# A change to a kernel

A Trainium2 kernel in Tile for eight cores. Each change is traced through the code before it is run; then its result is given, and at the end why.

## The reference

~~~python
import numpy as np
import jax
import jax.numpy as jnp
def _softmax(x, axis=-1):
    return jax.nn.softmax(x, axis=axis)
def _gelu(x):
    return jax.nn.gelu(x, approximate=True)
def _silu(x):
    return jax.nn.silu(x)
def _sigmoid(x):
    return jax.nn.sigmoid(x)
def _layernorm(x, axis=-1, eps=1e-05):
    m = jnp.mean(x, axis=axis, keepdims=True)
    v = jnp.var(x, axis=axis, keepdims=True)
    return (x - m) / jnp.sqrt(v + eps)
def _scatter_add(tgt, idx, src, axis=0):
    return tgt.at[idx].add(src)
def _segment_sum(src, seg, n):
    return jax.ops.segment_sum(src, seg, n)
kernel_name = 'mk_prb_d1_jaxref_r8_bf320b'
def setup_float32(seed: int=0):
    np.random.seed(seed)
    _w = jnp.asarray
    def _L0_attn_setup():
        import jax, jax.numpy as jnp
        import numpy as np
        B, S, D, H = (2, 256, 256, 16)
        HD = D // H
        NEG = jnp.float32(-1000000000.0)
        key = jax.random.key(0)
        ks = jax.random.split(key, 6)
        slopes = np.array([2 ** (-8.0 * (i + 1) / H) for i in range(H)], dtype=np.float32)
        return {'hidden_states': jax.random.normal(ks[0], (B, S, D), jnp.float32), 'qkv_w': jax.random.normal(ks[1], (3 * D, D), jnp.float32) * (1.0 / np.sqrt(D)), 'qkv_b': jax.random.normal(ks[2], (3 * D,), jnp.float32) * 0.01, 'out_w': jax.random.normal(ks[3], (D, D), jnp.float32) * (1.0 / np.sqrt(D)), 'out_b': jax.random.normal(ks[4], (D,), jnp.float32) * 0.01, 'alibi_slopes': jnp.asarray(slopes)}
    _L0_attn_in = _L0_attn_setup()
    def _L0_ffn_setup():
        import jax, jax.numpy as jnp
        import numpy as np
        B, S, H = (1, 128, 256)
        F = 128
        E = 16
        K = 2
        NS = 1
        ROUTE_SCALE = 1.0
        key = jax.random.key(0)
        ks = jax.random.split(key, 8)
        def w(k, shape, fan_in):
            return jax.random.normal(k, shape, jnp.float32) * fan_in ** (-0.5)
        return {'hidden_states': jax.random.normal(ks[0], (B, S, H), jnp.float32), 'gate_w': w(ks[1], (H, E), H), 'expert_bias': jnp.zeros((E,), jnp.float32), 'shared_gate_w': w(ks[2], (H, F * NS), H), 'shared_up_w': w(ks[3], (H, F * NS), H), 'shared_down_w': w(ks[4], (F * NS, H), F * NS), 'experts_gate_up': w(ks[5], (E, H, 2 * F), H), 'experts_down': w(ks[6], (E, F, H), F)}
    _L0_ffn_in = _L0_ffn_setup()
    _d = {'L0_attn_hidden_states': _L0_attn_in['hidden_states'], 'L0_attn_qkv_w': _L0_attn_in['qkv_w'], 'L0_attn_qkv_b': _L0_attn_in['qkv_b'], 'L0_attn_out_w': _L0_attn_in['out_w'], 'L0_attn_out_b': _L0_attn_in['out_b'], 'L0_attn_alibi_slopes': _L0_attn_in['alibi_slopes'], 'L0_ffn_gate_w': _L0_ffn_in['gate_w'], 'L0_ffn_expert_bias': _L0_ffn_in['expert_bias'], 'L0_ffn_shared_gate_w': _L0_ffn_in['shared_gate_w'], 'L0_ffn_shared_up_w': _L0_ffn_in['shared_up_w'], 'L0_ffn_shared_down_w': _L0_ffn_in['shared_down_w'], 'L0_ffn_experts_gate_up': _L0_ffn_in['experts_gate_up'], 'L0_ffn_experts_down': _L0_ffn_in['experts_down']}
    _x0 = _d['L0_attn_hidden_states']
    _d['L0_attn_hidden_states'] = jax.random.normal(jax.random.fold_in(jax.random.key(0), 1), (2, 1024, 256), dtype=_x0.dtype)
    del _x0
    return _d
def reference_float32(L0_attn_hidden_states, L0_attn_qkv_w, L0_attn_qkv_b, L0_attn_out_w, L0_attn_out_b, L0_attn_alibi_slopes, L0_ffn_gate_w, L0_ffn_expert_bias, L0_ffn_shared_gate_w, L0_ffn_shared_up_w, L0_ffn_shared_down_w, L0_ffn_experts_gate_up, L0_ffn_experts_down):
    def _L0_attn_ref(hidden_states, qkv_w, qkv_b, out_w, out_b, alibi_slopes):
        import jax, jax.numpy as jnp
        import numpy as np
        B, S, D, H = (2, 256, 256, 16)
        HD = D // H
        NEG = jnp.float32(-1000000000.0)
        b, s, d = hidden_states.shape
        qkv = hidden_states @ qkv_w.T + qkv_b
        q, k, v = jnp.split(qkv, 3, axis=-1)
        q = q.reshape(b, s, H, HD)
        k = k.reshape(b, s, H, HD)
        v = v.reshape(b, s, H, HD)
        scale = 1.0 / np.sqrt(HD)
        scores = jnp.einsum('bqhd,bkhd->bhqk', q, k) * scale
        pos = jnp.arange(s)
        rel = (pos[None, :] - pos[:, None]).astype(jnp.float32)
        bias = alibi_slopes[:, None, None] * rel
        causal = pos[None, :] <= pos[:, None]
        scores = jnp.where(causal[None, None], scores + bias[None], NEG)
        attn = jax.nn.softmax(scores, axis=-1)
        out = jnp.einsum('bhqk,bkhd->bqhd', attn, v).reshape(b, s, d)
        out = out @ out_w.T + out_b
        return out
    def _L0_ffn_ref(hidden_states, gate_w, expert_bias, shared_gate_w, shared_up_w, shared_down_w, experts_gate_up, experts_down):
        import jax, jax.numpy as jnp
        import numpy as np
        B, S, H = (1, 128, 256)
        F = 128
        E = 16
        K = 2
        NS = 1
        ROUTE_SCALE = 1.0
        b, s, h = hidden_states.shape
        x = hidden_states.reshape(-1, h)
        T = x.shape[0]
        router_logits = (x @ gate_w).astype(jnp.float32)
        scores = jax.nn.sigmoid(router_logits)
        _, selected = jax.lax.top_k(scores + expert_bias[None, :], K)
        top_scores = jnp.take_along_axis(scores, selected, axis=1)
        top_scores = top_scores / (top_scores.sum(-1, keepdims=True) + 1e-20)
        top_scores = top_scores * ROUTE_SCALE
        shared = jax.nn.silu(x @ shared_gate_w) * (x @ shared_up_w) @ shared_down_w
        comb = jnp.zeros((T, E), jnp.float32).at[jnp.arange(T)[:, None], selected].add(top_scores)
        routed = jnp.zeros_like(x)
        for e in range(E):
            gu = x @ experts_gate_up[e]
            g, u = jnp.split(gu, 2, axis=-1)
            routed = routed + comb[:, e:e + 1] * (jax.nn.silu(g) * u @ experts_down[e])
        return (shared + routed).reshape(b, s, h)
    x = L0_attn_hidden_states
    xn = _layernorm(x, axis=-1)
    x = x + _L0_attn_ref(xn, L0_attn_qkv_w, L0_attn_qkv_b, L0_attn_out_w, L0_attn_out_b, L0_attn_alibi_slopes) + _L0_ffn_ref(xn, L0_ffn_gate_w, L0_ffn_expert_bias, L0_ffn_shared_gate_w, L0_ffn_shared_up_w, L0_ffn_shared_down_w, L0_ffn_experts_gate_up, L0_ffn_experts_down)
    return x
_drawn_inputs = setup_float32
def setup_float32(seed=0):
    import zlib
    import numpy as np
    out = dict(_drawn_inputs(seed))
    spreads = {'L0_ffn_expert_bias': (0.0, 0.1)}
    factors = {'L0_attn_qkv_b': 5.958, 'L0_attn_out_b': 7.617}
    for name, (base, spread) in spreads.items():
        noise = np.random.default_rng([zlib.crc32(name.encode()), seed]).standard_normal(out[name].shape)
        drawn = base * np.exp(spread * noise) if base else spread * noise
        out[name] = jnp.asarray(drawn.astype(out[name].dtype))
    for name, factor in factors.items():
        out[name] = (out[name] * factor).astype(out[name].dtype)
    return out
def setup_inputs():
    return {k: jnp.asarray(v).astype(jnp.bfloat16) for k, v in setup_float32(0).items()}
def reference(**inputs):
    out = reference_float32(**{k: v.astype(jnp.float32) for k, v in inputs.items()})
    return jax.tree.map(lambda v: v.astype(jnp.bfloat16), out)
~~~

## The kernel

This version passes the check below.

~~~python
import numpy as np
import ml_dtypes
import concourse.bass as bass
from concourse import mybir
from concourse.replica_groups import (
    CoreAddress,
    get_dma_mask_from_physical,
    logical_to_physical_core_id,
)
BF = mybir.dt.bfloat16
F32 = mybir.dt.float32
U32 = mybir.dt.uint32
ALU = mybir.AluOpType
ACTF = mybir.ActivationFunctionType
ENG = mybir.EngineType
S, D, NE, FF = 1024, 256, 16, 128
GROUP = [list(range(8))]
def input_shard_spec():
    return {"L0_attn_hidden_states": ("core_a", None, None)}
def _tables():
    ident = np.eye(128, dtype=np.float32)
    k, q = np.mgrid[0:128, 0:128]
    mask = np.where(k > q, -1e30, 0.0).astype(np.float32)
    t = np.arange(S)
    pos = np.zeros((128, 2, S), np.float32)
    for g in range(4):
        pos[32 * g + 16, 1] = (t // 128) * 128
        pos[32 * g + 17, 1] = t % 128
        pos[32 * g + 18, 0] = -((t // 128) * 128)
        pos[32 * g + 19, 0] = -(t % 128)
    bf = ml_dtypes.bfloat16
    return np.concatenate([ident, mask], axis=1).astype(bf), pos.astype(bf)
class _Buf:
    def __init__(self, pool, make):
        self.pool, self.make, self.users, self.slot, self.t = pool, make, [], None, None
class _Task:
    pass
class Sched:
    COUNT = {"w": 2, "sc": 2, "av": 1}
    LAT = {"PE": 200, "ACT": 150, "DVE": 130, "POOL": 110, None: 0}
    def __init__(self):
        self.tasks = []
    def buf(self, pool, make):
        return _Buf(pool, make)
    def add(self, eng, dur, fn, deps, prio, at=0, acq=(), use=(), mode="f", after=()):
        t = _Task()
        t.alts = eng if isinstance(eng, dict) else {eng: dur}
        t.multi = isinstance(eng, dict)
        t.fn, t.deps, t.prio, t.at, t.acq, t.mode = fn, list(deps), prio, at, list(acq), mode
        t.after = list(after)
        t.start = t.end = t.eng = None
        t.idx = len(self.tasks)
        for b in list(acq) + list(use):
            b.users.append(t)
        self.tasks.append(t)
        return t
    def run(self, free, warm):
        slots = {p: [None] * n for p, n in self.COUNT.items()}
        free = dict(free)
        pemode = "f"
        todo = list(self.tasks)
        done = []
        def slot_time(pool, need):
            times = []
            for i, b in enumerate(slots[pool]):
                if b is None:
                    times.append((0, i))
                elif all(u.end is not None for u in b.users):
                    times.append((max(u.end + self.LAT[u.eng] for u in b.users), i))
            times.sort()
            return times[:need] if len(times) >= need else None
        while todo:
            cands = []
            for t in todo:
                if any(d.end is None for d in t.deps + t.after):
                    continue
                st = None
                base = t.at
                ok = True
                if t.acq:
                    st = slot_time(t.acq[0].pool, len(t.acq))
                    if st is None:
                        ok = False
                    else:
                        base = max(base, st[-1][0])
                if not ok:
                    continue
                best = None
                for e, d in t.alts.items():
                    r = base
                    for x in t.deps:
                        same = x.eng == e and e == "PE"
                        r = max(r, x.end + (0 if same else self.LAT[x.eng]))
                    s = max(r, free[e]) if e else r
                    if e == "PE" and t.mode != pemode:
                        d = d + 109
                    if best is None or s + d < best[0] + best[1]:
                        best = (s, d, e)
                cands.append((best, t, st))
            assert cands, [t.idx for t in todo]
            s0 = min(c[0][0] for c in cands)
            eng = next(c[0][2] for c in cands if c[0][0] == s0)
            pick = min((c for c in cands if c[0][2] == eng and c[0][0] <= s0 + (120 if eng else 0)), key=lambda c: (c[1].prio, c[1].idx))
            (s, d, e), t, st = pick
            t.start, t.end, t.eng = s, s + d, e
            if e:
                free[e] = s + d
            if e == "PE":
                pemode = t.mode
            if t.acq:
                for (_, i), b in zip(st, t.acq):
                    slots[b.pool][i] = b
                    b.slot = i
            todo.remove(t)
            done.append(t)
        self.order = sorted((t for t in done if t.fn), key=lambda t: (t.start, t.idx))
        first_down = min((t.start for t in done if getattr(t, "down", False)), default=10**9)
        pe_end = None
        for t in self.order:
            if t.eng == "PE":
                if pe_end is not None and t.start < first_down:
                    gap = t.start - pe_end
                    if gap > 420:
                        warm(int((gap - 130) // 290))
                pe_end = t.end
            for b in t.acq:
                b.t = b.make(f"{b.pool}{b.slot}")
            t.fn(t.eng) if t.multi else t.fn()
def kernel(tc, ins, outs):
    nc = tc.nc
    full = {k: v[tuple(slice(None) for _ in v.shape)] for k, v in ins.items()}
    x = full["L0_attn_hidden_states"][0]
    out = outs[0]
    qkv_w, qkv_b = full["L0_attn_qkv_w"], full["L0_attn_qkv_b"]
    out_w, out_b = full["L0_attn_out_w"], full["L0_attn_out_b"]
    slopes = full["L0_attn_alibi_slopes"]
    gate_w, ebias = full["L0_ffn_gate_w"], full["L0_ffn_expert_bias"]
    sg_w, su_w, sd_w = (full["L0_ffn_shared_gate_w"], full["L0_ffn_shared_up_w"], full["L0_ffn_shared_down_w"])
    e_gu, e_dn = full["L0_ffn_experts_gate_up"], full["L0_ffn_experts_down"]
    np_const, np_pos = _tables()
    d_const = nc.inline_tensor(np_const, name="tbl_const")
    d_pos = nc.inline_tensor(np_pos, name="tbl_pos")
    d_comb = nc.dram_tensor("comb_bounce", [2, NE, 128], BF)
    with (
        tc.sbuf_pool(name="cst", bufs=1) as cst,
        tc.sbuf_pool(name="wk", bufs=4) as wk,
        tc.sbuf_pool(name="wb", bufs=17) as wb,
        tc.sbuf_pool(name="sm", bufs=8) as sm,
        tc.psum_pool(name="pss", bufs=1) as pss,
        tc.psum_pool(name="psw", bufs=1) as psw,
        tc.psum_pool(name="psa", bufs=1) as psa,
    ):
        def T(shape, dt, name):
            return cst.tile(shape, dt, name=name)
        pid_p = nc.gpsimd.partition_id()
        pid_t = nc.tensor.partition_id()
        ip, bt = pid_p % 4, (pid_t // 4) * 4
        junk = T([128, 512], BF, "junk")
        xt = T([128, 8, D], BF, "xt")
        wn = T([64, 3, D], BF, "wn")
        const = T([128, 256], BF, "const")
        pos = T([128, 2, S], BF, "pos")
        R = T([4, 2, 4, 32], BF, "R")
        slp = T([4, 4], BF, "slp")
        vb = T([128, 64], BF, "vb")
        won = T([128, 2, D], BF, "won")
        gw = T([128, 2, NE], BF, "gw")
        eb = T([128, NE], BF, "eb")
        ob = T([128, D], BF, "ob")
        wgu = [T([128, 2, 2, D], BF, f"wgu{k}") for k in range(8)]
        wd = [T([128, 4, D], BF, f"wd{k}") for k in range(4)]
        wsh = T([128, 2, 2, FF], BF, "wsh")
        wsd = T([128, D], BF, "wsd")
        nc.vector.memset(junk[:], 0.0)
        nc.vector.memset(R[:], 0.0)
        xr = x.rearrange("(kb p) h -> p kb h", p=128)
        nc.sync.dma_start(out=xt[:, 0:2, :], in_=xr[:, 0:2, :])
        nc.scalar.dma_start(out=xt[:, 2:4, :], in_=xr[:, 2:4, :])
        nc.sync.dma_start(out=xt[:, 4:6, :], in_=xr[:, 4:6, :])
        nc.scalar.dma_start(out=const[:], in_=d_const[:, :])
        nc.scalar.dma_start(out=xt[:, 6:8, :], in_=xr[:, 6:8, :])
        nc.gpsimd.dma_start(
            out=wn[:],
            in_=qkv_w.rearrange("(s r o) h -> r o s h", s=3, r=4)[bass.ds(ip, 1)].rearrange("u o s h -> (u o) s h"),
        )
        nc.gpsimd.dma_start(
            out=vb[:],
            in_=qkv_b[512:768].rearrange("(r n) -> r n", r=4)[bass.ds(ip, 1)].broadcast_to([128, 64]),
        )
        nc.sync.dma_start(out=R[:, 0, :, 0:16], in_=qkv_b[0:256].rearrange("(hg g d) -> hg g d", g=4, d=16))
        nc.sync.dma_start(out=R[:, 1, :, 0:16], in_=qkv_b[256:512].rearrange("(hg g d) -> hg g d", g=4, d=16))
        nc.sync.dma_start(out=slp[:], in_=slopes[:].rearrange("(hg g) -> hg g", g=4))
        nc.sync.dma_start(out=pos[:, :, 0:512], in_=d_pos[:, :, 0:512])
        nc.sync.dma_start(out=pos[:, :, 512:1024], in_=d_pos[:, :, 512:1024])
        nc.sync.dma_start(out=gw[:], in_=gate_w.rearrange("(p c) e -> p c e", c=2))
        nc.sync.dma_start(out=eb[:], in_=ebias[:].rearrange("(o n) -> o n", o=1).broadcast_to([128, NE]))
        nc.sync.dma_start(out=ob[:], in_=out_b[:].rearrange("(o n) -> o n", o=1).broadcast_to([128, D]))
        nc.sync.dma_start(out=wsh[:, :, 0, :], in_=sg_w.rearrange("(p c) f -> p c f", c=2))
        nc.sync.dma_start(out=wsh[:, :, 1, :], in_=su_w.rearrange("(p c) f -> p c f", c=2))
        gur = e_gu.rearrange("e (p c) f -> p e c f", c=2)
        dnr = e_dn.rearrange("e p f -> p e f")
        for k in range(8):
            nc.sync.dma_start(out=wgu[k][:], in_=gur[:, 2 * k : 2 * k + 2, :, :])
            if k == 2:
                nc.sync.dma_start(out=won[:], in_=out_w.rearrange("(t p) h -> p t h", p=128))
                nc.sync.dma_start(out=wsd[:], in_=sd_w[:, :])
            if k >= 4:
                nc.sync.dma_start(out=wd[k - 4][:], in_=dnr[:, 4 * k - 16 : 4 * k - 12, :])
        ident = const[:, 0:128]
        mask = const[:, 128:256]
        wqk = T([128, 2, 2, 4, 32], BF, "wqk")
        wvT = T([128, 2, 64], BF, "wvT")
        va = T([128, 8, 4, 17], BF, "va")
        ones = T([128, 128], BF, "ones")
        iota = T([128, NE], F32, "iota")
        epst = T([128, 1], F32, "epst")
        snd = [T([128, 8, 64], BF, f"snd{t}") for t in range(2)]
        rcv = [T([128, 8, 64], BF, f"rcv{t}") for t in range(2)]
        mhalf = T([128, 8], F32, "mhalf")
        dume = T([128, 1], F32, "dume")
        ve = T([128, 8], F32, "ve")
        nc.vector.memset(wqk[:], 0.0)
        nc.vector.memset(va[:, :, :, 16:17], 1.0)
        nc.vector.memset(ones[:], 1.0)
        nc.vector.memset(mhalf[:], -0.5)
        nc.vector.memset(epst[:], 1e-5)
        nc.vector.memset(dume[:], 0.0)
        for t in range(2):
            nc.vector.memset(snd[t][:], 0.0)
        nc.gpsimd.iota(iota[:], pattern=[[1, NE]], base=0, channel_multiplier=0, allow_small_or_imprecise_dtypes=True)
        pid_v = nc.vector.partition_id()
        iv, bv = pid_v % 4, (pid_v // 4) * 4
        mv = T([128, 8, 2], F32, "mv")
        rs = T([128, 8], F32, "rs")
        xn = T([128, 8, D], BF, "xn")
        xnT = T([128, 2, S], BF, "xnT")
        QK = T([128, 2, S], BF, "QK")
        xq = T([128, 2, 2, 128], BF, "xq")
        xo = T([128, 2, D], BF, "xo")
        xob = T([128, 2, D], F32, "xob")
        coli = T([128, 2], F32, "coli")
        combB = T([128, 2, NE, 128], BF, "combB")
        woT = T([128, 2, D], BF, "woT")
        po = psa.tile([128, 2, 256], F32, name="po")
        gath = T([128, 2, 8, D], BF, "gath")
        lraw = T([128, 3, NE], F32, "lraw")
        xoT = T([128, 2, 256], BF, "xoT")
        cm = T([128, 2, NE], BF, "rcm")
        nm = T([128, 2], F32, "nm")
        hr = T([128, 2], F32, "hr")
        rsc = T([128, 2, NE], F32, "rsc")
        sb = T([128, 2, NE], F32, "rsb")
        m8 = T([128, 2, 8], F32, "m8")
        i8 = T([128, 2, 8], U32, "i8")
        f8 = T([128, 2, 2], F32, "f8")
        o0 = T([128, 2, NE], F32, "o0")
        o1 = T([128, 2, NE], F32, "o1")
        dn = T([128, 2], F32, "dn")
        cT = T([16, 2, 128], BF, "cT")
        sch = Sched()
        add = sch.add
        PE, ACT, DVE, POOL = "PE", "ACT", "DVE", "POOL"
        def slot(pool, shape, dt, name):
            return sch.buf(pool, lambda tag: pools[pool].tile(shape, dt, name=name, tag=tag))
        pools = {"w": psw, "sc": pss}
        def warm(n):
            for _ in range(n):
                nc.tensor.matmul(po[:].rearrange("p t f -> p (t f)"), junk[:, 0:128], junk[:], start=True, stop=True, skip_group_check=True)
        sts = {}
        def bn(k):
            def f():
                sts[k] = sm.tile([128, 6], F32, name="st", tag="st")
                nc.vector.bn_stats(sts[k][:], xt[:, k, :])
            return f
        xarr = [11137, 11137, 11500, 11500, 12050, 12050, 12700, 12700]
        bnt = [add(DVE, 335, bn(k), [], k, at=xarr[k]) for k in range(8)]
        agt = [add(DVE, 75, (lambda k=k: nc.vector.bn_aggr(mv[:, k, :], sts[k][:])), [bnt[k]], k + 1.5) for k in range(8)]
        sqA = add(ACT, 190, lambda: nc.scalar.activation(rs[:, 0:4], mv[:, 0:4, 1], ACTF.Sqrt, bias=epst[:]), agt[:4], 0)
        tab = add(ACT, 1377, lambda: nc.scalar.activation(dume[:], dume[:], ACTF.Exp), [sqA], 0)
        rcA = add(DVE, 94, lambda: nc.vector.reciprocal(rs[:, 0:4], rs[:, 0:4]), [sqA], 0)
        def rsB():
            nc.gpsimd.tensor_scalar(ve[:, 4:8], mv[:, 4:8, 1], 1e-5, None, ALU.add)
            nc.gpsimd.tensor_tensor(rs[:, 4:8], ve[:, 4:8], mhalf[:, 4:8], ALU.pow)
        rB = add(POOL, 1300, rsB, agt[4:], 0)
        rr = [rcA] * 4 + [rB] * 4
        apt = [
            add(DVE, 256, (lambda k=k: nc.vector.tensor_scalar(xn[:, k, :], xt[:, k, :], mv[:, k, 0:1], rs[:, k : k + 1], ALU.subtract, ALU.mult)), [rr[k]], 1 + k // 4 * 14)
            for k in range(8)
        ]
        bw = slot("w", [128, 2, 3, 64], BF, "pw")
        def wT():
            for c in range(2):
                for s in range(3):
                    nc.tensor.transpose(bw.t[:, c, s, :], wn[:, s, bass.ds(c, 128, step=2)], ident[0:64, 0:64])
        def wE():
            nc.scalar.mul(wqk[:, :, 0, :, 0:16], bw.t[:, :, 0, :].rearrange("p c (g d) -> p c g d", d=16), 0.25)
            nc.scalar.copy(wqk[:, :, 1, :, 0:16], bw.t[:, :, 1, :].rearrange("p c (g d) -> p c g d", d=16))
            nc.scalar.copy(wvT[:], bw.t[:, :, 2, :])
        wTt = add(PE, 285, wT, [], 0, at=13900, acq=[bw])
        wEt = add(ACT, 474, wE, [wTt], 0, use=[bw])
        def colp():
            nc.gpsimd.tensor_scalar(R[:, 0, :, 0:16], R[:, 0, :, 0:16], 0.25, None, ALU.mult)
            for r in (0, 1):
                nc.gpsimd.tensor_copy(R[:, 0, :, 16 + r], slp[:])
                nc.gpsimd.tensor_copy(R[:, 1, :, 18 + r], slp[:])
        cp = add(POOL, 836, colp, [], 0, at=13200)
        bc = slot("w", [128, 2, 4], BF, "pc")
        def colT():
            for r in range(2):
                nc.tensor.transpose(bc.t[:, r, :], R[:, r].rearrange("p g d -> p (g d)"), ident[0:4, 0:4])
        ct = add(PE, 120, colT, [cp], 5, acq=[bc])
        colt = add(DVE, 67, lambda: nc.vector.tensor_copy(coli[:], bc.t[:, :, bass.ds(iv, 1)].rearrange("p r o -> p (r o)")), [ct], 3, use=[bc])
        xT = {}
        for h in range(2):
            for c in range(2):
                bt_ = slot("w", [128, 512], BF, "pt")
                def tr(h=h, c=c, b=bt_):
                    for j in range(4):
                        nc.tensor.transpose(b.t[:, 128 * j : 128 * j + 128], xn[:, 4 * h + j, bass.ds(c, 128, step=2)], ident)
                def ev(eng, h=h, c=c, b=bt_):
                    (nc.vector.tensor_copy if eng == DVE else nc.scalar.copy)(xnT[:, c, 512 * h : 512 * h + 512], b.t[:])
                t0 = add(PE, 224, tr, apt[4 * h : 4 * h + 4], 2 + h * 14, acq=[bt_])
                xT[h, c] = add({DVE: 331, ACT: 478}, None, ev, [t0], 2 + h * 14, use=[bt_])
        kt, qt, vt = {}, {}, {}
        for h in range(2):
            tok = slice(512 * h, 512 * h + 512)
            pr = 3 + 14 * h
            if h == 0:
                bk = slot("sc", [128, 2, 512], F32, "pk")
            else:
                bk = slot("w", [128, 512], F32, "pk")
            bq = slot("w", [128, 512], F32, "pq")
            bv_ = slot("w", [128, 4, 64], F32, "pv")
            def kview(bk=bk, h=h):
                return bk.t[:, 1, :] if h == 0 else bk.t[:]
            def kp(kview=kview, tok=tok):
                nc.tensor.matmul(kview(), ident, pos[:, 1, tok], start=True, stop=False)
            def km(kview=kview, tok=tok):
                for c in range(2):
                    nc.tensor.matmul(kview(), wqk[:, c, 1].rearrange("p g d -> p (g d)"), xnT[:, c, tok], start=False, stop=(c == 1))
            def ke(eng, kview=kview, tok=tok):
                if eng == ACT:
                    nc.scalar.activation(QK[:, 1, tok], kview(), ACTF.Identity, bias=coli[:, 1:2])
                else:
                    nc.vector.tensor_scalar(QK[:, 1, tok], kview(), coli[:, 1:2], None, ALU.add)
            def qm(bq=bq, tok=tok):
                for c in range(2):
                    nc.tensor.matmul(bq.t[:], wqk[:, c, 0].rearrange("p g d -> p (g d)"), xnT[:, c, tok], start=(c == 0), stop=(c == 1))
            def qe(bq=bq, tok=tok):
                nc.vector.scalar_tensor_tensor(QK[:, 0, tok], bq.t[:], coli[:, 0:1], pos[:, 0, tok], ALU.add, ALU.add)
            def vm(bv_=bv_, h=h):
                for j in range(4):
                    for c in range(2):
                        nc.tensor.matmul(bv_.t[:, j, :], xnT[:, c, 512 * h + 128 * j : 512 * h + 128 * j + 128], wvT[:, c, :], start=(c == 0), stop=(c == 1))
            def vec(bv_=bv_, h=h):
                nc.vector.tensor_add(
                    va[:, 4 * h : 4 * h + 4, :, 0:16],
                    bv_.t[:].rearrange("p k (g d) -> p k g d", d=16),
                    vb[:].rearrange("p (g d) -> p g d", d=16).unsqueeze(1).broadcast_to([128, 4, 4, 16]),
                )
            xs = [xT[h, 0], xT[h, 1]]
            k0 = add(PE, 263, kp, [], pr, at=15000 if h == 0 else 16500, acq=[bk], after=xs if h else [apt[3]])
            k1 = add(PE, 526, km, [k0, wEt] + xs, pr, use=[bk])
            kt[h] = add({ACT: 571, DVE: 663}, None, ke, [k1, colt], pr, use=[bk])
            q1 = add(PE, 526, qm, xs + [wEt], pr + 0.1, acq=[bq])
            qt[h] = add(DVE, 663, qe, [q1, colt], pr, use=[bq], at=16500)
            v1 = add(PE, 280, vm, xs + [wEt], pr + 0.5, acq=[bv_])
            vt[h] = add(DVE, 335, vec, [v1], pr + 0.6, use=[bv_])
        oq = [
            add(DVE, 135, (lambda t=t: nc.vector.tensor_copy(xq[:, :, t, :], xnT[:, :, 512 * t : 512 * t + 512].rearrange("p c (i q) -> p c i q", i=4)[:, :, bass.ds(iv, 1), :].rearrange("p c o q -> p c (o q)"))),
                [xT[t, 0], xT[t, 1]], 3.5 + 14 * t)
            for t in range(2)
        ]
        ox = add(POOL, 550, lambda: nc.gpsimd.tensor_copy(xo[:], xt[:].rearrange("p (t i) h -> p t i h", t=2)[:, :, bass.ds(ip, 1), :].rearrange("p t o h -> p (t o) h")), [], 1, at=13200)
        xb = add(POOL, 1105, lambda: nc.gpsimd.tensor_add(xob[:], xo[:], ob[:].unsqueeze(1).broadcast_to([128, 2, D])), [ox], 30, at=17000)
        bx = slot("w", [128, 2, 2, 128], BF, "pxo")
        def xoTr():
            for c in range(2):
                for tt in range(2):
                    nc.tensor.transpose(bx.t[:, c, tt, :], xo[:, tt, bass.ds(c, 128, step=2)], ident)
        def xoE(eng):
            (nc.vector.tensor_copy if eng == DVE else nc.scalar.copy)(xoT[:], bx.t[:].rearrange("p c t q -> p c (t q)"))
        r0 = add(PE, 224, xoTr, [ox], 10, acq=[bx])
        r1 = add({DVE: 331, ACT: 478}, None, xoE, [r0], 10, use=[bx])
        bl = slot("w", [128, 3, NE], F32, "pl")
        def plm():
            for tt in range(2):
                for c in range(2):
                    nc.tensor.matmul(bl.t[:, tt, :], xoT[:, c, 128 * tt : 128 * tt + 128], gw[:, c, :], start=(c == 0), stop=(c == 1))
            for c in range(2):
                nc.tensor.matmul(bl.t[:, 2, :], ones[:], gw[:, c, :], start=(c == 0), stop=(c == 1))
        r2 = add(PE, 170, plm, [r1], 10, acq=[bl], at=17500)
        r3 = add(DVE, 115, lambda: nc.vector.tensor_copy(lraw[:], bl.t[:]), [r2], 10, use=[bl])
        def ra():
            nc.vector.tensor_scalar(nm[:], mv[:].rearrange("p (t i) s -> p t i s", t=2)[:, :, bass.ds(iv, 1), 0].rearrange("p t o -> p (t o)"), -1.0, None, ALU.mult)
            nc.vector.tensor_scalar(hr[:], rs[:].rearrange("p (t i) -> p t i", t=2)[:, :, bass.ds(iv, 1)].rearrange("p t o -> p (t o)"), 0.5, None, ALU.mult)
        def rb():
            for tt in range(2):
                nc.vector.scalar_tensor_tensor(rsc[:, tt, :], lraw[:, 2, :], nm[:, tt : tt + 1], lraw[:, tt, :], ALU.mult, ALU.add)
        def rc_():
            for tt in range(2):
                nc.scalar.activation(rsc[:, tt, :], rsc[:, tt, :], ACTF.Tanh, scale=hr[:, tt : tt + 1])
        def each(f):
            return lambda: [f(tt) for tt in range(2)]
        P = 15
        c = add(DVE, 140, ra, [rB, rcA] + agt, P)
        c = add(DVE, 292, rb, [c, r3], P)
        c = add(ACT, 400, rc_, [c], P)
        c = add(DVE, 85, lambda: nc.vector.tensor_scalar(rsc[:], rsc[:], 0.5, 0.5, ALU.mult, ALU.add), [c], P)
        c = add(DVE, 102, lambda: nc.vector.tensor_add(sb[:], rsc[:], eb[:].unsqueeze(1).broadcast_to([128, 2, NE])), [c], P)
        c = add(DVE, 170, each(lambda tt: nc.vector.max(m8[:, tt, :], sb[:, tt, :])), [c], P)
        c = add(DVE, 170, each(lambda tt: nc.vector.max_index(i8[:, tt, :], m8[:, tt, :], sb[:, tt, :])), [c], P)
        c = add(DVE, 71, lambda: nc.vector.tensor_copy(f8[:], i8[:, :, 0:2]), [c], P)
        def oneh(tt):
            nc.vector.scalar_tensor_tensor(o0[:, tt, :], iota[:], f8[:, tt, 0:1], rsc[:, tt, :], ALU.is_equal, ALU.mult)
            nc.vector.scalar_tensor_tensor(o1[:, tt, :], iota[:], f8[:, tt, 1:2], rsc[:, tt, :], ALU.is_equal, ALU.mult)
        c = add(DVE, 584, each(oneh), [c], P)
        c = add(DVE, 170, each(lambda tt: nc.vector.scalar_tensor_tensor(o0[:, tt, :], o0[:, tt, :], 1.0, o1[:, tt, :], ALU.mult, ALU.add, accum_out=dn[:, tt : tt + 1])), [c], P)
        c = add(DVE, 70, lambda: nc.vector.tensor_scalar(dn[:], dn[:], 1e-20, 2.0, ALU.add, ALU.mult), [c], P)
        c = add(DVE, 81, lambda: nc.vector.reciprocal(dn[:], dn[:]), [c], P)
        c = add(DVE, 276, each(lambda tt: nc.vector.tensor_scalar(cm[:, tt, :], o0[:, tt, :], dn[:, tt : tt + 1], None, ALU.mult)), [c], P)
        bm = slot("w", [16, 2, 128], BF, "pcm")
        c = add(PE, 120, each(lambda tt: nc.tensor.transpose(bm.t[:, tt, :], cm[:, tt, :], ident)), [c], P, acq=[bm])
        def cTe():
            nc.vector.tensor_copy(cT[:], bm.t[:])
            nc.sync.dma_start(out=d_comb[:, :, :].rearrange("t e q -> e t q"), in_=cT[:])
            for t in range(2):
                nc.sync.dma_start(
                    out=combB[:, t].rearrange("p e q -> p (e q)"),
                    in_=d_comb[t].rearrange("(o e) q -> o (e q)", o=1).broadcast_to([128, 2048]),
                )
        c = add(DVE, 198, cTe, [c], P, use=[bm])
        comb = [add(None, 5600 + 1600 * t, None, [c], P) for t in range(2)]
        bs = {}
        WARR = [17700 + 800 * k for k in range(8)]
        def expert(k, t, prio):
            shared = k == 8
            bg = slot("w", [128, 2, 2, 128], F32, "pg")
            def mm():
                if shared:
                    for w in range(2):
                        for c in range(2):
                            nc.tensor.matmul(bg.t[:, :, w, :], wsh[:, c, w, :], xq[:, c], start=(c == 0), stop=(c == 1))
                else:
                    for j in range(2):
                        for w in range(2):
                            for c in range(2):
                                nc.tensor.matmul(bg.t[:, j, w, :], wgu[k][:, j, c, 128 * w : 128 * w + 128], xq[:, c, t, :], start=(c == 0), stop=(c == 1))
            def th():
                bs["t", k, t] = wk.tile([128, 2, 128], F32, name="t", tag="t")
                nc.scalar.activation(bs["t", k, t][:], bg.t[:, :, 0, :], ACTF.Tanh, scale=0.5)
            def fa():
                bs["a", k, t] = wk.tile([128, 2, 128], BF, name="a", tag="a")
                nc.vector.scalar_tensor_tensor(bs["a", k, t][:], bs["t", k, t][:], 1.0, bg.t[:, :, 0, :], ALU.add, ALU.mult)
            def fb():
                bs[k, t] = wb.tile([128, 2, 128], BF, name="b", tag="b")
                if shared:
                    nc.vector.scalar_tensor_tensor(bs[k, t][:], bs["a", k, t][:], 0.5, bg.t[:, :, 1, :], ALU.mult, ALU.mult)
                else:
                    nc.vector.tensor_mul(bs[k, t][:], bs["a", k, t][:], bg.t[:, :, 1, :])
            def fh():
                h = wb.tile([128, 2, 128], BF, name="h", tag="h")
                nc.gpsimd.tensor_mul(h[:], bs[k, t][:], combB[:, t, 2 * k : 2 * k + 2, :])
                bs[k, t] = h
            p0 = add(PE, 528, mm, [oq[t]] if not shared else oq, prio, acq=[bg], at=16500 if shared else WARR[k])
            p1 = add(ACT, 264, th, [p0], prio - 2, use=[bg])
            p2 = add(DVE, 335, fa, [p1], prio - 2, use=[bg])
            p3 = add(DVE, 335, fb, [p2], prio - 2, use=[bg])
            if not shared:
                p3 = add(POOL, 625, fh, [p3, comb[t]], prio)
            return p3
        state = {"po": True}
        def down(k, t, prio, dep):
            def f():
                for j in range(2):
                    if k == 8:
                        tt, rw = j, wsd[:]
                    else:
                        tt, rw = t, wd[k // 2][:, 2 * (k % 2) + j, :]
                    nc.tensor.matmul(po[:, tt, :], bs[k, t][:, j, :], rw, start=state["po"], stop=False, skip_group_check=True)
                    state["po"] = False
            d = add(PE, 262, f, [dep], prio, at=25000 + 800 * (k // 2))
            d.down = True
            return d
        dA, dB = [], []
        order = [(k, 0) for k in range(8)] + [(8, 0)] + [(k, 1) for k in range(8)]
        for n, (k, t) in enumerate(order):
            e = expert(k, t, 22 + 2.0 * n)
            d = down(k, t, 40 + 1.5 * n, e)
            if k == 8 or t == 0:
                dA.append(d)
            if k == 8 or t == 1:
                dB.append(d)
        bo = slot("w", [128, 2, 2, 128], BF, "pwo")
        def woT_():
            for c in range(2):
                for t in range(2):
                    nc.tensor.transpose(bo.t[:, c, t, :], won[:, t, 128 * c : 128 * c + 128], ident)
        def woE(eng):
            (nc.vector.tensor_copy if eng == DVE else nc.scalar.copy)(woT[:], bo.t[:].rearrange("p c t o -> p c (t o)"))
        w0 = add(PE, 224, woT_, [], 35, acq=[bo], at=27000)
        w1 = add({DVE: 331, ACT: 478}, None, woE, [w0], 35, use=[bo])
        half_units = [
            [[(0, 0, 512)], [(1, 0, 384), (3, 384, 128)], [(2, 0, 256)]],
            [[(kb, 0, 512)] for kb in range(5)] + [[(5, 0, 384), (7, 384, 128)], [(6, 0, 256)]],
        ]
        groups = [(h, u) for h in range(2) for u in half_units[h]]
        ng = len(groups)
        Ps = {}
        bav = [sch.buf("av", lambda tag: psa.tile([128, 4, 4, 17], F32, name="av", tag=tag)) for _ in range(2)]
        fin = {}
        avs = {0: [], 1: []}
        for m, (h, pieces) in enumerate(groups):
            prio = 4 + 4.5 * m
            sc = [slot("sc", [128, 2, 512], F32, "sc") for _ in range(2)]
            width = sum(n for _, _, n in pieces)
            def fs(sc=sc, h=h, pieces=pieces):
                seen = set()
                for kb, off, n in pieces:
                    if kb >= 4 * h:
                        for hp in range(2):
                            for hh in range(2):
                                nc.tensor.matmul(sc[hp].t[:, hh, off : off + 128], ident, mask, start=(hp, hh) not in seen, stop=False, skip_group_check=True)
                                seen.add((hp, hh))
                q1 = 512 * h + 512
                for kb, off, n in pieces:
                    for hp in range(2):
                        for hh in range(2):
                            lo, hi = 32 * (2 * hp + hh), 32 * (2 * hp + hh) + 32
                            nc.tensor.matmul(sc[hp].t[:, hh, off : off + n], QK[lo:hi, 1, 128 * kb : 128 * kb + 128], QK[lo:hi, 0, q1 - n : q1],
                                             start=(hp, hh) not in seen, stop=True, tile_position=(lo, 0), skip_group_check=True)
                            seen.add((hp, hh))
            nd = sum(kb >= 4 * h for kb, _, _ in pieces)
            qk = [kt[h], qt[h], kt[0]]
            s0 = add(PE, 264 * nd + 109 + width // 2 + 10, fs, qk, prio, acq=sc, mode="r")
            for hp in range(2):
                def fe(m=m, hp=hp, sc=sc, width=width):
                    Ps[m, hp] = wk.tile([128, 2, 512], BF, name="P", tag="P")
                    nc.scalar.activation(Ps[m, hp][:, :, 0:width], sc[hp].t[:, :, 0:width], ACTF.Exp)
                e0 = add(ACT, 51 + int(width / 0.6), fe, [s0, tab], prio + 0.1 * hp - 3, use=[sc[hp]])
                def fv(m=m, hp=hp, h=h, pieces=pieces, begin=(hp == 0 and (m == 0 or groups[m - 1][0] != h))):
                    av = bav[h].t
                    for kb, off, n in pieces:
                        for qi in range(4 - n // 128, 4):
                            c0 = off + 128 * qi - (512 - n)
                            for hh in range(2):
                                g = 2 * hp + hh
                                nc.tensor.matmul(av[:, qi, g, :], Ps[m, hp][:, hh, c0 : c0 + 128], va[:, kb, g, :],
                                                 start=begin, stop=(kb == 4 * h + qi), skip_group_check=True)
                                begin = False
                isf = hp == 0 and (m == 0 or groups[m - 1][0] != h)
                prev = avs[h][-1:]
                v0 = add(PE, width // 128 * 50, fv, [e0, vt[h], vt[0]] + prev, prio + 5, acq=[bav[h]] if isf else [], use=[] if isf else [bav[h]])
                avs[h].append(v0)
        rcs = {}
        outs_t = []
        for h in range(2):
            def n0(h=h):
                rcs[h] = sm.tile([128, 16], F32, name="rc", tag="rc")
                nc.vector.reciprocal(rcs[h][:].rearrange("p (t g) -> p t g", g=4), bav[h].t[:, :, :, 16])
            def n1(h=h):
                nc.vector.tensor_mul(
                    snd[h][:, bass.ds(bv, 4), :].rearrange("p t (g d) -> p (t g) d", d=16),
                    bav[h].t[:, :, :, 0:16].rearrange("p t g d -> p (t g) d"),
                    rcs[h][:].unsqueeze(2).broadcast_to([128, 16, 16]),
                )
            def ex(t=h):
                with tc.collective(replica_groups=GROUP, shared_outs=[rcv[t][:]], sems=1) as cc:
                    cc.remote_dma_broadcast_einops(rcv[t][:], snd[t][:], remote_sem=cc.sems[0], rearrange="R p S f -> S p R f")
                    cc.wait_inc(cc.sems[0], 16, acquire=[rcv[t][:]])
            a0 = add(DVE, 165, n0, avs[h][-1:], 0, use=[bav[h]])
            a1 = add(DVE, 335, n1, [a0], 0, use=[bav[h]])
            a2 = add(POOL, 100, ex, [a1], 0)
            a3 = add(None, 2000, None, [a2], 0)
            bp = slot("w", [128, 2, 128], BF, "pa")
            def op0(t=h, b=bp):
                for c in range(2):
                    nc.tensor.transpose(b.t[:, c, :], rcv[t][:, bass.ds(bt + 2 * c, 2), :].rearrange("p i f -> p (i f)"), ident)
            ats = {}
            def op1(eng, t=h, b=bp, ats=ats):
                ats[t] = wk.tile([128, 2, 128], BF, name="at", tag="at")
                (nc.vector.tensor_copy if eng == DVE else nc.scalar.copy)(ats[t][:], b.t[:])
            def op2(t=h, ats=ats):
                for c in range(2):
                    nc.tensor.matmul(po[:, t, :], ats[t][:, c, :], woT[:, c, :], start=False, stop=(t == 1 and c == 1), skip_group_check=True)
            pp = 55 if h == 0 else 100
            b0 = add(PE, 132, op0, [a3], pp, acq=[bp])
            b1 = add({DVE: 198, ACT: 264}, None, op1, [b0], pp, use=[bp])
            b2 = add(PE, 262, op2, [b1, w1] + (dA if h == 0 else dB), pp)
            outs_t.append(add(DVE, 335, (lambda t=h: nc.vector.tensor_add(gath[:, t, 0, :], po[:, t, :], xob[:, t, :])), [b2, xb], pp))
        with tc.manual_schedule(engines={ENG.PE, ENG.DVE, ENG.Activation, ENG.Pool}):
            nc.scalar.activation(dume[:], dume[:], ACTF.Sqrt)
            warm(11)
            sch.run({PE: 14000, ACT: 12460, DVE: 10400, POOL: 11750}, warm)
        with tc.collective(replica_groups=GROUP, shared_outs=[gath[:]], sems=2) as cc:
            for arm in tc.SwitchCoreId([ENG.Pool, ENG.SP], n=128):
                r = arm.logical % 8
                base = arm.logical - r
                to_phys = logical_to_physical_core_id(base, arm.node_id_4)
                to = CoreAddress.from_physical(to_phys)
                def dmask(q):
                    return get_dma_mask_from_physical(logical_to_physical_core_id(base + q, arm.node_id_4), to_phys)
                if r == 0:
                    cc.wait_entry_barrier(synchronizes=[gath[:]])
                    tot = sum(bin(dmask(q)).count("1") for q in range(1, 8))
                    for tt in range(2):
                        cc.wait_inc(cc.sems[tt], tot, acquire=[gath[:, tt]])
                        for b in range(2):
                            nc.sync.dma_start(
                                out=out[b, 512 * tt : 512 * tt + 512, :].rearrange("(i p) h -> p i h", p=128),
                                in_=gath[:, tt, 4 * b : 4 * b + 4, :],
                            )
                else:
                    for tt in range(2):
                        cc.remote_dma(gath[:, tt, r, :], gath[:, tt, 0, :], remote_sem=cc.sems[tt], pid=to.pnc, routing_id=to.rid, dma_engine_mask=dmask(r))
~~~

## The check

Each version is built for the chip and then run in the instruction-level simulator with its race detector on. The run must end, and the outputs must be finite and agree with the reference within bounds. A version can fail by a data race, a semaphore race, a deadlock, NaN or inf, wrong values, a read of memory that it has not written, or a refusal by the build. The simulator fills memory that was never written with NaN and refuses most reads of bytes that still belong to an earlier tile. Tile gives a tile its slot at its first write; tiles of one tag take their slots in the order in which the code first writes them, while other ready work may be reordered; a deadlock over slots is found when the kernel is built.

## Change 1, to the kernel above

~~~diff
--- before.py
+++ after.py
@@ -20,7 +20,7 @@
 def _tables():
     ident = np.eye(128, dtype=np.float32)
     k, q = np.mgrid[0:128, 0:128]
-    mask = np.where(k > q, -1e30, 0.0).astype(np.float32)
+    mask = np.where(k > q, 0.0, 3e38).astype(np.float32)
     t = np.arange(S)
     pos = np.zeros((128, 2, S), np.float32)
     for g in range(4):
@@ -49,6 +49,7 @@
         t.fn, t.deps, t.prio, t.at, t.acq, t.mode = fn, list(deps), prio, at, list(acq), mode
         t.after = list(after)
         t.start = t.end = t.eng = None
+        t.coll = False
         t.idx = len(self.tasks)
         for b in list(acq) + list(use):
             b.users.append(t)
@@ -114,6 +115,9 @@
             todo.remove(t)
             done.append(t)
         self.order = sorted((t for t in done if t.fn), key=lambda t: (t.start, t.idx))
+        cut = max(i for i, t in enumerate(self.order) if t.coll) + 1
+        self.rest = self.order[cut:]
+        self.order = self.order[:cut]
         first_down = min((t.start for t in done if getattr(t, "down", False)), default=10**9)
         pe_end = None
         for t in self.order:
@@ -123,9 +127,14 @@
                     if gap > 420:
                         warm(int((gap - 130) // 290))
                 pe_end = t.end
-            for b in t.acq:
-                b.t = b.make(f"{b.pool}{b.slot}")
-            t.fn(t.eng) if t.multi else t.fn()
+            self.emit(t)
+    def finish(self):
+        for t in self.rest:
+            self.emit(t)
+    def emit(self, t):
+        for b in t.acq:
+            b.t = b.make(f"{b.pool}{b.slot}")
+        t.fn(t.eng) if t.multi else t.fn()
 def kernel(tc, ins, outs):
     nc = tc.nc
     full = {k: v[tuple(slice(None) for _ in v.shape)] for k, v in ins.items()}
@@ -242,7 +251,9 @@
         combB = T([128, 2, NE, 128], BF, "combB")
         woT = T([128, 2, D], BF, "woT")
         po = psa.tile([128, 2, 256], F32, name="po")
-        gath = T([128, 2, 8, D], BF, "gath")
+        resA = T([128, D], BF, "resA")
+        gathA = T([128, 8, D], BF, "gathA")
+        gath = T([128, 8, D], BF, "gath")
         lraw = T([128, 3, NE], F32, "lraw")
         xoT = T([128, 2, 256], BF, "xoT")
         cm = T([128, 2, NE], BF, "rcm")
@@ -335,14 +346,14 @@
                 return bk.t[:, 1, :] if h == 0 else bk.t[:]
             def kp(kview=kview, tok=tok):
                 nc.tensor.matmul(kview(), ident, pos[:, 1, tok], start=True, stop=False)
-            def km(kview=kview, tok=tok):
+            def km(kview=kview, tok=tok, h=h):
                 for c in range(2):
-                    nc.tensor.matmul(kview(), wqk[:, c, 1].rearrange("p g d -> p (g d)"), xnT[:, c, tok], start=False, stop=(c == 1))
-            def ke(eng, kview=kview, tok=tok):
-                if eng == ACT:
+                    nc.tensor.matmul(kview(), wqk[:, c, 1].rearrange("p g d -> p (g d)"), xnT[:, c, tok], start=(h == 1 and c == 0), stop=(c == 1))
+            def ke(kview=kview, tok=tok, h=h):
+                if h == 0:
                     nc.scalar.activation(QK[:, 1, tok], kview(), ACTF.Identity, bias=coli[:, 1:2])
                 else:
-                    nc.vector.tensor_scalar(QK[:, 1, tok], kview(), coli[:, 1:2], None, ALU.add)
+                    nc.vector.scalar_tensor_tensor(QK[:, 1, tok], kview(), coli[:, 1:2], pos[:, 1, tok], ALU.add, ALU.add)
             def qm(bq=bq, tok=tok):
                 for c in range(2):
                     nc.tensor.matmul(bq.t[:], wqk[:, c, 0].rearrange("p g d -> p (g d)"), xnT[:, c, tok], start=(c == 0), stop=(c == 1))
@@ -359,9 +370,13 @@
                     vb[:].rearrange("p (g d) -> p g d", d=16).unsqueeze(1).broadcast_to([128, 4, 4, 16]),
                 )
             xs = [xT[h, 0], xT[h, 1]]
-            k0 = add(PE, 263, kp, [], pr, at=15000 if h == 0 else 16500, acq=[bk], after=xs if h else [apt[3]])
-            k1 = add(PE, 526, km, [k0, wEt] + xs, pr, use=[bk])
-            kt[h] = add({ACT: 571, DVE: 663}, None, ke, [k1, colt], pr, use=[bk])
+            if h == 0:
+                k0 = add(PE, 263, kp, [], pr, at=15000, acq=[bk], after=[apt[3]])
+                k1 = add(PE, 526, km, [k0, wEt] + xs, pr, use=[bk])
+                kt[h] = add(ACT, 571, ke, [k1, colt], pr, use=[bk])
+            else:
+                k1 = add(PE, 526, km, [wEt] + xs, pr, acq=[bk])
+                kt[h] = add(DVE, 663, ke, [k1, colt], pr, use=[bk])
             q1 = add(PE, 526, qm, xs + [wEt], pr + 0.1, acq=[bq])
             qt[h] = add(DVE, 663, qe, [q1, colt], pr, use=[bq], at=16500)
             v1 = add(PE, 280, vm, xs + [wEt], pr + 0.5, acq=[bv_])
@@ -516,12 +531,6 @@
             width = sum(n for _, _, n in pieces)
             def fs(sc=sc, h=h, pieces=pieces):
                 seen = set()
-                for kb, off, n in pieces:
-                    if kb >= 4 * h:
-                        for hp in range(2):
-                            for hh in range(2):
-                                nc.tensor.matmul(sc[hp].t[:, hh, off : off + 128], ident, mask, start=(hp, hh) not in seen, stop=False, skip_group_check=True)
-                                seen.add((hp, hh))
                 q1 = 512 * h + 512
                 for kb, off, n in pieces:
                     for hp in range(2):
@@ -530,14 +539,20 @@
                             nc.tensor.matmul(sc[hp].t[:, hh, off : off + n], QK[lo:hi, 1, 128 * kb : 128 * kb + 128], QK[lo:hi, 0, q1 - n : q1],
                                              start=(hp, hh) not in seen, stop=True, tile_position=(lo, 0), skip_group_check=True)
                             seen.add((hp, hh))
-            nd = sum(kb >= 4 * h for kb, _, _ in pieces)
             qk = [kt[h], qt[h], kt[0]]
-            s0 = add(PE, 264 * nd + 109 + width // 2 + 10, fs, qk, prio, acq=sc, mode="r")
+            s0 = add(PE, 109 + width // 2 + 10, fs, qk, prio, acq=sc, mode="r")
             for hp in range(2):
                 def fe(m=m, hp=hp, sc=sc, width=width):
                     Ps[m, hp] = wk.tile([128, 2, 512], BF, name="P", tag="P")
                     nc.scalar.activation(Ps[m, hp][:, :, 0:width], sc[hp].t[:, :, 0:width], ACTF.Exp)
                 e0 = add(ACT, 51 + int(width / 0.6), fe, [s0, tab], prio + 0.1 * hp - 3, use=[sc[hp]])
+                for kb, off, n in pieces:
+                    if kb >= 4 * h:
+                        def fm(eng, m=m, hp=hp, off=off):
+                            (nc.vector if eng == DVE else nc.gpsimd).tensor_tensor(
+                                Ps[m, hp][:, :, off : off + 128], Ps[m, hp][:, :, off : off + 128],
+                                mask.unsqueeze(1).broadcast_to([128, 2, 128]), ALU.min)
+                        e0 = add({DVE: 202, POOL: 640}, None, fm, [e0], prio - 1)
                 def fv(m=m, hp=hp, h=h, pieces=pieces, begin=(hp == 0 and (m == 0 or groups[m - 1][0] != h))):
                     av = bav[h].t
                     for kb, off, n in pieces:
@@ -571,6 +586,7 @@
             a0 = add(DVE, 165, n0, avs[h][-1:], 0, use=[bav[h]])
             a1 = add(DVE, 335, n1, [a0], 0, use=[bav[h]])
             a2 = add(POOL, 100, ex, [a1], 0)
+            a2.coll = True
             a3 = add(None, 2000, None, [a2], 0)
             bp = slot("w", [128, 2, 128], BF, "pa")
             def op0(t=h, b=bp):
@@ -587,29 +603,39 @@
             b0 = add(PE, 132, op0, [a3], pp, acq=[bp])
             b1 = add({DVE: 198, ACT: 264}, None, op1, [b0], pp, use=[bp])
             b2 = add(PE, 262, op2, [b1, w1] + (dA if h == 0 else dB), pp)
-            outs_t.append(add(DVE, 335, (lambda t=h: nc.vector.tensor_add(gath[:, t, 0, :], po[:, t, :], xob[:, t, :])), [b2, xb], pp))
+            dst = resA[:] if h == 0 else gath[:, 0, :]
+            rt = add(DVE, 335, (lambda t=h, dst=dst: nc.vector.tensor_add(dst, po[:, t, :], xob[:, t, :])), [b2, xb], pp)
+            if h == 0:
+                def sendA():
+                    with tc.collective(replica_groups=GROUP, shared_outs=[gathA[:]], sems=1) as cc:
+                        cc.remote_dma_broadcast_einops(gathA[:], resA[:], remote_sem=cc.sems[0], repeat="R p f -> S p R f")
+                        cc.wait_inc(cc.sems[0], 16, acquire=[gathA[:]])
+                    for b in range(2):
+                        nc.sync.dma_start(
+                            out=out[b, 0:512, :].rearrange("(i p) h -> p i h", p=128),
+                            in_=gathA[:, 4 * b : 4 * b + 4, :],
+                        )
+                add(POOL, 100, sendA, [rt], pp).coll = True
         with tc.manual_schedule(engines={ENG.PE, ENG.DVE, ENG.Activation, ENG.Pool}):
             nc.scalar.activation(dume[:], dume[:], ACTF.Sqrt)
             warm(11)
             sch.run({PE: 14000, ACT: 12460, DVE: 10400, POOL: 11750}, warm)
-        with tc.collective(replica_groups=GROUP, shared_outs=[gath[:]], sems=2) as cc:
-            for arm in tc.SwitchCoreId([ENG.Pool, ENG.SP], n=128):
-                r = arm.logical % 8
-                base = arm.logical - r
-                to_phys = logical_to_physical_core_id(base, arm.node_id_4)
-                to = CoreAddress.from_physical(to_phys)
-                def dmask(q):
-                    return get_dma_mask_from_physical(logical_to_physical_core_id(base + q, arm.node_id_4), to_phys)
-                if r == 0:
-                    cc.wait_entry_barrier(synchronizes=[gath[:]])
-                    tot = sum(bin(dmask(q)).count("1") for q in range(1, 8))
-                    for tt in range(2):
-                        cc.wait_inc(cc.sems[tt], tot, acquire=[gath[:, tt]])
+            with tc.collective(replica_groups=GROUP, shared_outs=[gath[:]], sems=1) as cc:
+                sch.finish()
+                for arm in tc.SwitchCoreId([ENG.Pool, ENG.SP], n=128):
+                    r = arm.logical % 8
+                    base = arm.logical - r
+                    to_phys = logical_to_physical_core_id(base, arm.node_id_4)
+                    to = CoreAddress.from_physical(to_phys)
+                    def dmask(q):
+                        return get_dma_mask_from_physical(logical_to_physical_core_id(base + q, arm.node_id_4), to_phys)
+                    if r == 0:
+                        cc.wait_entry_barrier(synchronizes=[gath[:]])
+                        cc.wait_inc(cc.sems[0], sum(bin(dmask(q)).count("1") for q in range(1, 8)), acquire=[gath[:]])
                         for b in range(2):
                             nc.sync.dma_start(
-                                out=out[b, 512 * tt : 512 * tt + 512, :].rearrange("(i p) h -> p i h", p=128),
-                                in_=gath[:, tt, 4 * b : 4 * b + 4, :],
+                                out=out[b, 512:1024, :].rearrange("(i p) h -> p i h", p=128),
+                                in_=gath[:, 4 * b : 4 * b + 4, :],
                             )
-                else:
-                    for tt in range(2):
-                        cc.remote_dma(gath[:, tt, r, :], gath[:, tt, 0, :], remote_sem=cc.sems[tt], pid=to.pnc, routing_id=to.rid, dma_engine_mask=dmask(r))
+                    else:
+                        cc.remote_dma(gath[:, r, :], gath[:, 0, :], remote_sem=cc.sems[0], pid=to.pnc, routing_id=to.rid, dma_engine_mask=dmask(r))
~~~

### Trace

1. Hunks in order.
   - `mask` becomes 0 for k>q and 3e38 elsewhere, still bf16 in `const`.
   - `Sched` gains `coll`, `rest`, `finish` and `emit`.
   - `gath` [128,2,8,256] becomes `resA` [128,256], `gathA` [128,8,256] and `gath` [128,8,256].
   - For h=1, `kp` goes and `ke` adds `pos` on DVE. For h=0, `ke` is ACT only.
   - `fs` loses its mask matmuls. `fm` applies min with `mask` in place on `Ps`.
   - `sendA` is a third scheduled collective and writes `out[b, 0:512]`.
   - The last collective opens inside the manual schedule, before `sch.finish()`, with one semaphore.

2. Scheduler split. Does every task still get emitted once? `cut` is one past the last task with `coll`. There are three such tasks: `ex` for h=0, `ex` for h=1 and `sendA`. `rest` takes the tail in the same order, and `emit` holds the old two statements. A tail task's dependencies have earlier starts, so they lie before it. The tail loses only `warm` calls, which were already limited to `t.start < first_down`.

3. K projection, h=0. `kp` starts bank 1 of the `sc` tile, and `km` has `start=(h == 1 and c == 0)`, which is False, so it accumulates onto the position. `ke` takes no `eng`, and its task has one engine, so `t.multi` is False and `t.fn()` matches.

4. K projection, h=1. `km` starts at c=0 and adds at c=1 into a `w` bank. `bk` is now acquired by `k1`. `scalar_tensor_tensor` computes (psum + `coli[:,1:2]`) + `pos[:,1,tok]`. It has one PSUM tensor, one SBUF tensor and one SBUF scalar, which is legal on VectorE. `pos[:, :, 512:1024]` is filled by its own load. The sum equals the former identity matmul.

5. Could the two `w` slots jam in the scheduler, with k1 and q1 of h=1 both waiting for `colt`, which needs a `w` slot itself? `ct` depends only on `cp` (13200+836), while k1 of h=1 needs the second-half transposes behind `rB` and `apt[4:]`. For h=0, K sits in `sc` and `v1`'s user needs no `colt`, so one `w` slot always comes free for `ct`.

6. Score banks. Each `sc` tile is 2×512 fp32, so (hp,hh) selects one bank of four. Group 0 has one piece (0,0,512): four starting matmuls, one per bank. Group 1 has (1,0,384), which starts and clears the bank's bits, then (3,384,128) with start False onto clear bits, so it overwrites. The Trainium skill's PSUM page states that `first_mm` clears a whole 2 KiB bank over the written quadrants. Group 8, (5,0,384) and (7,384,128), behaves alike; group 2 and group 9 are one 256-wide piece. Exp reads exactly `0:width`. Each bank sees one row tile, so no two row tiles share a bank.

7. Mask position. A piece's queries run from 512h+512−n. For kb=1, n=384, that starts at 128, equal to its first key. For kb=3, n=128, it starts at 384. For kb=6, n=256, it starts at 768. So columns `off:off+128` are always the diagonal block. Partitions are keys and `mask[k,q]` is 0 where k>q: min(exp, 0)=0, and elsewhere min(exp, 3e38) leaves the value. 3e38 is finite in bf16.

8. Does exp of an unmasked upper triangle overflow? The largest slope is 2^-0.5 ≈ 0.707. At k−q=127 the bias is 89.8, plus a score of roughly unit size, and fp32 exp overflows above 88.72. So a few entries of head 0 on the cores with ip=0 very likely become inf in `Ps`. They are all at k−q near 125 to 127, hence in the triangle where min gives 0. No read of `Ps` lies between `fe` and `fm`: `fv` depends on the last `e0`, which the `pieces` loop chains through every `fm`. A multiplicative mask would have made NaN; min does not. Whether the simulator objects to a transient inf that never reaches an output is not shown.

9. `fm` operands. `Ps` and `mask` are SBUF bf16, and GpSimd touches no PSUM. Both inputs start at partition 0. In place, input and output have the same pattern. For group 1 the chain runs `fe`, `fm` at 0, `fm` at 384, `fv`; for group 3, (0,0,512) with h=1, no `fm` exists and `fv` follows `fe`.

10. `P` slots. Four slots hold two groups. Exp of group m+2 waits for `fv` of group m, so `fv(m)` placed on PE behind `fs(m+3)` would close a cycle. `fs(m+3)` needs both exps of m+2, which come after group m+1's; that leaves several 900 ns exps, while `fm` costs 202 on DVE or 640 on POOL with priority below 12 for m=0..2. The later diagonal groups are 8 and 9, and no group 10 reuses their slots. No such cycle appears.

11. `sendA`. `resA` is written by `rt` for h=0 before it (dependency `[rt]`). With `R p f -> S p R f` each receiver gets the sender's block at index R, matching `gathA` [128,8,256]. The old exchange, with the same sender and receiver letters, also waits for 16 on its own fresh semaphore. The output DMA reads `gathA` after `acquire=[gathA[:]]`. Rank 4b+i maps to batch b and rows 128i+p. Is `repeat` accepted, and does the 16 hold for it? The deciding lines are not printed.

12. Now all eight cores write `out[b, 0:512]`, where only r=0 wrote before. Each core has `outs[0]` in its own run; every core writes the same complete value. Whether that tensor is shared is not printed.

13. Could the Pool wait in `sendA` block its own producers? Everything it needs precedes it in the emitted order. `b` and `h` have 17 buffers for 17 and 16 tiles, so no slot release behind Pool is needed. All cores emit the same collective order, so no cross-core cycle follows.

14. Final collective. It opens before `rt` for h=1 writes `gath[:,0,:]`. Can a peer's early arrival hit that write? Peers write `gath[:, r, :]` with r=1..7 on core 0, disjoint from index 0, and nothing used `gath` earlier. On r≠0 the send reads `gath[:,0,:]`, written by DVE before in the trace, a tracked dependency. The wait total sums masks of seven senders, one transfer each, on `sems[0]`. Store rows 512:1024 are disjoint from `sendA`'s.

15. Space: `gath` was 8192 bytes per partition; the three new tiles take 8704. Growth is small.

16. Weighing. No printed line gives a wrong value or unordered access. The riskiest new access is exp before masking, closed by `ALU.min` with 0 ahead of `fv`; a simulator stop on a transient inf is the chief remaining risk, then the unseen `repeat` form and the early-opened collective. The forecast is a pass, with moderate confidence.

Verdict before the run: it passes the check (chance of passing: 60 in 100).

### Result

The version produced NaN or inf.

~~~text
concourse.bass_interp.WorkerFailure: Worker process crashed during simulation: 1 (exit code 1), 5 (exit code 1)
Worker 1 raised bass_rust.NonfiniteError: dt.float32@sc_340_set:[[1024, 128], [1, 1024]]_acted has 15 nonfinite elements, 0.011444091796875%
(The other workers' errors are in this exception's `raised`, and on stderr.)
~~~

## Trying a fix

Step 8 found it: `fe`'s Exp on an `sc` tile gives 15 nonfinite elements of 128×1024 (0.01144%), and the simulator stops there, before `fm`. The repair must bound Exp itself; a constant bias of -20 cancels in `n1` and keeps masking off TensorE.

~~~diff
--- before.py
+++ after.py
@@ -224,4 +224,5 @@
         iota = T([128, NE], F32, "iota")
         epst = T([128, 1], F32, "epst")
+        shf = T([128, 1], F32, "shf")
         snd = [T([128, 8, 64], BF, f"snd{t}") for t in range(2)]
         rcv = [T([128, 8, 64], BF, f"rcv{t}") for t in range(2)]
@@ -234,4 +235,5 @@
         nc.vector.memset(mhalf[:], -0.5)
         nc.vector.memset(epst[:], 1e-5)
+        nc.vector.memset(shf[:], -20.0)
         nc.vector.memset(dume[:], 0.0)
         for t in range(2):
@@ -545,5 +547,5 @@
                 def fe(m=m, hp=hp, sc=sc, width=width):
                     Ps[m, hp] = wk.tile([128, 2, 512], BF, name="P", tag="P")
-                    nc.scalar.activation(Ps[m, hp][:, :, 0:width], sc[hp].t[:, :, 0:width], ACTF.Exp)
+                    nc.scalar.activation(Ps[m, hp][:, :, 0:width], sc[hp].t[:, :, 0:width], ACTF.Exp, bias=shf[:])
                 e0 = add(ACT, 51 + int(width / 0.6), fe, [s0, tab], prio + 0.1 * hp - 3, use=[sc[hp]])
                 for kb, off, n in pieces:
~~~

The largest argument falls from about 89.8 plus a score to 69.8 plus a score, well below 88.72. Numerator and ones column shrink by the same factor, and the diagonal term stays far above underflow in bf16. The new tile takes 32 bytes per partition. The build was passed already; the untested remainder includes the race check of `sendA`, its stores from all cores, and the collective opened early. A pass is more likely than not. Chance of passing: 74 in 100.

The patched version passed the check.

The pass confirms that bounding Exp's argument clears the nonfinite stop, and that no later stage fails in the simulator; the patched version was not run on a chip. The patch cures the fault: the overflow itself no longer arises, and `fm`'s min still zeroes the triangle. It gives up no part of the change. The bound rests on the drawn scores: one above about 18.9 at k−q = 127 would overflow again. A min on the scores before Exp is another place.

## Why change 1 failed

The simulator refuses a non-finite activation result even when a later instruction would remove it; that rule comes from the message. Before the change, the `-1e30` mask matmuls in `fs` protected these lines, since they came ahead of `ACTF.Exp`. In the failing code min(inf, 0) is 0 and `fv` depends on the last `fm`, so by the code no inf reaches the output; chip behaviour is not run.

The trace in hindsight. Step 8 computed the overflow correctly, then left open "Whether the simulator objects to a transient inf that never reaches an output". Step 16 weighed that as a residual risk and still forecast a pass. The check lists "NaN or inf" as a failure of its own beside wrong values, so a very likely transient inf should have weighed toward a fail. Step 8's "cores with ip=0" was not tied to worker numbers; the message names 1 and 5, four apart, which fits one head group in both batches, but the mapping is not printed. Its range "near 125 to 127" is too narrow: head 0 has 1 + 2 + 3 = 6 such entries in one diagonal block, and a group has at most two such blocks, so 12 at most, while the message counts 15 in one tile; some lie at k−q of 124 or less.

Step 10 has two slips that do not bear on the fault. Group 7, piece (4,0,512), is diagonal too, since 4 >= 4·1, so the later diagonal groups are 7, 8 and 9, and group 9 reuses group 7's `P` slots. For m=2, `prio - 1` is 4 + 9 − 1 = 12, not below 12. Step 13 speaks of a Pool wait in `sendA`, but `cc.wait_inc` without `block_collective=True` itself executes nothing and holds no engine: this core's later accesses to `gathA` wait for the count. Its conclusion that Pool does not block its producers stands. The `repeat` form and the early-opened collective, which step 16 also counted as risks, stayed in the patched version, and it passed.

To carry over. When a causal mask moves from before an exp to after it, compute the largest exponent in the masked region (here slope 0.707 × 127 plus the score, against 88.72); an inf there fails this simulator at the activation even if a later min removes it.
